# A change to a kernel

A Trainium2 kernel in raw Bass. Each change is traced through the code before it is run; then its result is given, and at the end why.

## The inputs

The reference program's inputs, by name, type and shape:

~~~text
x: float32 [4, 512, 512]
ctx_1024: float32 [4, 512, 256]
L0_xattn_Wq: float32 [128, 256]
L0_xattn_bq: float32 [128]
L0_xattn_Wk: float32 [128, 256]
L0_xattn_bk: float32 [128]
L0_ffn_ln1_w: float32 [512]
L0_ffn_ln2_w: float32 [512]
L0_ffn_wq: float32 [512, 2048]
L0_ffn_wk: float32 [512, 2048]
L0_ffn_wv: float32 [512, 2048]
L0_ffn_wo: float32 [2048, 512]
L0_ffn_gate_w: float32 [16, 512]
L0_ffn_eg_w: float32 [16, 352, 512]
L0_ffn_eu_w: float32 [16, 352, 512]
L0_ffn_ed_w: float32 [16, 512, 352]
L0_ffn_sg_w: float32 [704, 512]
L0_ffn_su_w: float32 [704, 512]
L0_ffn_sd_w: float32 [512, 704]
~~~

## The kernel

This version passes the check below. Parts that the changes do not touch are left out, as marked.

~~~python
import math
from contextlib import ExitStack
import concourse.bass as bass
from concourse import mybir
F32 = mybir.dt.float32
F32R = mybir.dt.float32r
BF16 = mybir.dt.bfloat16
I32 = mybir.dt.int32
U32 = mybir.dt.uint32
ALU = mybir.AluOpType
ACT = mybir.ActivationFunctionType
AX = mybir.AxisListType
P = 128
NB = 4
S = 512
D = 512
DC = D // P
C = 256
CC = C // P
ST = S // P
T = NB * S
TT = T // P
# ... lines 23 to 25 left out
E = 16
TOPK = 6
I = 352
NSH = 2
NE = E + NSH
IT = [(0, 128), (128, 128), (256, 96)]
UNITS = (T * TOPK + E * (P - 1)) // P
GU, DN = 2 * DC * I, len(IT) * D
# ... lines 34 to 39 stand in the diff
assert NE * EW <= CHUNKS * CH and HP_CHUNKS % 2 == 0
LN_EPS = 1e-5
RMS_EPS = 1e-6
MASKED = -1e30
SCALE = float(HD) ** -0.5
ONE = 1
def matmul3(nc, out, lhs, rhs, start, stop):
# ... lines 47 to 49 left out
def high_qk(nc, qkT, corner, m, bank):
    w, scale = slice(P if m == 0 else 0, S), SCALE if m == 0 else 1.0
    nc.scalar.mul(corner[:, m, :], bank[:, 0:P], scale)
    return nc.scalar.mul(qkT[0][:, m, w], bank[:, w], scale)
def low_qk(nc, qkT, m, bank):
    w = slice(P if m == 0 else 0, S)
# ... lines 56 to 63 left out
def placing(nc, slab):
    place = [slab]
    def at(name, shape, dt=F32):
        t = nc.alloc_sbuf_tensor_at(name, shape, dt, offset=place[0])
        place[0] += 4 * math.prod(shape[1:])
        return t
    return at
def constants(nc, sem, ident, causal, neg_half, eps):
    made = sem("const_made")
    with nc.Block() as block:
        @block.gpsimd
        def _(pool):
            nc.gpsimd.memset(ident[:], 0.0).then_inc(made, 1)
            nc.gpsimd.memset(causal[:], 0.0).then_inc(made, 1)
            nc.gpsimd.memset(neg_half[:], -0.5).then_inc(made, 1)
            nc.gpsimd.memset(eps[:, 0, :], LN_EPS).then_inc(made, 1)
            nc.gpsimd.memset(eps[:, 1, :], RMS_EPS).then_inc(made, 1)
            pool.wait_ge(made, 5)
            nc.gpsimd.affine_select(out=ident[:], in_=ident[:], compare_op=ALU.not_equal, fill=1.0, base=0,
                                    pattern=[[-1, P]], channel_multiplier=1).then_inc(made, 1)
            nc.gpsimd.affine_select(out=causal[:], in_=causal[:], compare_op=ALU.is_ge, fill=MASKED, base=0,
                                    pattern=[[-1, P]], channel_multiplier=1).then_inc(made, 1)
def cross_attention(nc, sem, ps, ident, neg_half, eps, HS, hT, slab, x, ctxT, wqkT, bqk, ln1, spill,
                    next_raw, next_w, ld_next, next_wqk, qkT, corner):
    with ExitStack() as ctx:
        sb = lambda name, shape, dt=F32: ctx.enter_context(nc.sbuf_tensor(name, shape, dt))
        at = placing(nc, slab)
        space = [at(f"space1_{s}", [P, (ST + 1) * S], F32R) for s in ("hi", "lo")]
        prob = at("prob1", [P, ST, S])
        xT = [at(f"xT_{s}", [P, ST, S], F32R) for s in ("hi", "lo")]
        w_raw = at("wqk_raw", [P, 2, CC, P])
# ... lines 95 to 111 left out
        ps_qk, ps_e = ps[0:2], ps[2:4] + ps[0:2]
        ps_t = ps_m = ps[4:8]
        ld_w, ld_b, ld_x, ld_f = sem("ld_w"), sem("ld_b"), [sem(f"ld_x{u}") for u in range(2)], [sem(f"ld_f{u}") for u in range(2)]
# ... lines 115 to 132 left out
        def _(sp):
            sp.dma_start(w_raw[:], wqkT).then_inc(ld_w, 16)
            sp.dma_start(X[0][:], x[0]).then_inc(ld_x[0], 16)
            sp.dma_start(ln1b[:], ln1.partition_broadcast(P)).then_inc(ld_b, 16)
            sp.dma_start(feat[1][:], ctxT[1]).then_inc(ld_f[1], 16)
            sp.dma_start(X[1][:], x[1]).then_inc(ld_x[1], 16)
            for raw, src, landed in zip(next_raw, next_w, ld_next):
                sp.dma_start(raw, src).then_inc(landed, 16)
            for n in range(NB):
# ... lines 142 to 149 left out
                sp.dma_start(spill[n], X[u][:]).then_inc(spilled[u], 16)
                if n + 2 < NB:
                    sp.wait_ge(spilled[u], 16)
                    sp.wait_ge(act_hs, ST * (n + 1))
                    sp.dma_start(X[u][:], x[n + 2]).then_inc(ld_x[u], 16)
# ... lines 155 to 157 left out
        def _(pool):
            done = [0]
            def step(out, a, b, op):
                done[0] += 1
                nc.gpsimd.tensor_tensor(out, a, b, op).then_inc(pool_c, 1)
                pool.wait_ge(pool_c, done[0])
            def deviation(k, ready):
                step(rstd[:, k, :], mv[:, k, :, 1], eps[:, 0, :], ALU.add)
                step(rstd[:, k, :], rstd[:, k, :], neg_half[:, 0:ST], ALU.pow)
                step(shift[:, k, :], mv[:, k, :, 0], neg_half[:, 0:ST], ALU.mult)
# ... lines 168 to 176 left out
            for n in range(NB):
# ... lines 178 to 185 left out
                nc.gpsimd.tensor_tensor(rms[:], rms[:], neg_half[:, 0:ST], ALU.pow).then_inc(pool_x1, 1)
        @block.tensor
        def _(pe):
            def transposed(src, i, k):
                if k >= ST:
                    pe.wait_ge(dve_t, k - ST + 1)
                for j in range(ST):
                    last = nc.tensor.transpose(ps_t[i][:, j * P:(j + 1) * P], src[:, i, j * P:(j + 1) * P], ident[:])
                last.then_inc(pe_t, 1)
# ... lines 195 to 313 left out
        def _(dve):
            def statistics(n):
                dve.wait_ge(ld_x[n % 2], 16 * (n // 2 + 1))
# ... lines 317 to 384 left out
def self_attention(nc, sem, ps, ident, causal, HS, hT, slab, raw, ld_raw, wqk_0, qkT, corner, wqk, wv, wo, whole, split_w):
    STEPS = 2 * NB
    VG = TT // 2
    with ExitStack() as ctx:
        sb = lambda name, shape, dt=F32: ctx.enter_context(nc.sbuf_tensor(name, shape, dt))
        counters, count = counting(sem)
        at = placing(nc, slab)
# ... lines 392 to 413 left out
        first = [0, P, 2 * P, 3 * P]
        v_split = lambda v: slice(3 * (v // 2) + 2 * (v % 2), 3 * (v // 2) + 2 + v % 2)
        v_width = lambda v: slice(0, 2 * HD * (2 - v % 2))
        pool_hi, pool_lo, pool_0 = count("pool_hi"), count("pool_lo"), sem("pool_0")
# ... lines 418 to 422 left out
        dve_ri, pe_w, dve_acc = count("dve_ri"), count("pe_w"), count("dve_acc")
# ... lines 424 to 434 left out
        def _(sp):
# ... lines 436 to 439 left out
            def store_chunk(g, c, more=True):
                k, turn = c % 2, HP_CHUNKS // 2 * g + c // 2
                sp.wait_ge(chunk_low, ONE + HP_CHUNKS * g + c + 1)
                columns = bass.ds(CH * (HP_CHUNKS * g + c), CH)
                sp.dma_start(split_w[0][:, columns], chunk_hi[k][:].bitcast(F32)).then_inc(chunk_stored[k], 16)
                sp.dma_start(split_w[1][:, columns], chunk_raw[k][:]).then_inc(chunk_stored[k], 16)
                sp.wait_ge(chunk_stored[k], 32 * turn + 32)
# ... lines 447 to 464 left out
        def _(pool):
# ... lines 466 to 471 left out
            def split_chunk(g, c):
                k, turn = c % 2, HP_CHUNKS // 2 * g + c // 2
                pool.wait_ge(ld_chunk[k], 16 * turn + 16)
# ... lines 475 to 480 left out
            nc.gpsimd.memset(zero[:], 0.0).then_inc(pool_0, 1)
            pool.wait_ge(pool_0, 1)
            pool.wait_ge(ld_raw[1], 16)
            split(1, flat_v, 0)
            for buf in oT + wo_s:
                nc.gpsimd.memset(buf[:].bitcast(F32), 0.0).then_inc(pool_0, 1)
            for buf in pT:
                nc.gpsimd.memset(buf[:].bitcast(F32), 0.0).then_inc(pool_0, 1)
            nc.gpsimd.memset(rinv[:], 0.0).then_inc(pool_0, 1)
            def pair(g, last=False):
                for job in range(LAST_JOBS if last else JOBS):
# ... lines 492 to 494 left out
                    elif job == 1:
                        pool.wait_ge(pe_w, ONE + ST * (STEPS * g + 1))
                    elif job == 2:
                        pool.wait_ge(pe_qk, ONE + 2 * STEPS * g + 2 * NB)
                    else:
                        pool.wait_ge(pe_qk, ONE + 2 * STEPS * g + 2 * STEPS)
# ... lines 501 to 509 left out
        def _(pe):
# ... lines 511 to 519 left out
            pe.wait_ge(pool_0, 1)
            def pair(g, last=False):
                pe.wait_ge(pool_lo, ONE + JOBS * g + EARLY)
                for v in range(VG):
                    if v < 2:
                        pe.wait_ge(dve_qk, ONE + 2 * STEPS * g + v + 1)
# ... lines 526 to 533 left out
                for s in range(STEPS):
# ... lines 535 to 537 left out
                    more = s + 1 < STEPS or not last
# ... lines 539 to 548 left out
                    if s == 0:
                        pe.wait_ge(pool_0, 8)
# ... lines 551 to 561 left out
                    for k, i in enumerate(TILES):
                        if k < 2:
                            pe.wait_ge(dve_acc, ONE + ST * n + 3 + k)
# ... lines 565 to 590 left out
            pe.wait_ge(dve_o, ONE + STEPS * HP)
# ... lines 592 to 594 left out
        def _(act):
# ... lines 596 to 598 left out
            act.wait_ge(pool_0, 1)
            def pair(g, last=False):
# ... lines 601 to 605 left out
                for s in range(STEPS):
                    n = STEPS * g + s
                    if s == 0:
                        act.wait_ge(pool_0, 8)
# ... lines 610 to 614 left out
                    more = s + 1 < STEPS or not last
# ... lines 616 to 632 left out
        def _(dve):
# ... lines 634 to 641 left out
            def add_output(s, n):
                dve.wait_ge(dve_ri, ONE + n)
                dve.wait_ge(dve_acc, ONE + ST * n)
                for i in range(ST):
# ... lines 646 to 648 left out
                    nc.vector.scalar_tensor_tensor(out=hs, in0=ps_w[i][:], scalar=rinv[:, (s - 1) % 2, i:i + 1],
                                                   in1=hs, op0=ALU.mult, op1=ALU.add).then_inc(dve_acc, 1)
            dve.wait_ge(pool_0, 1)
            def pair(g, last=False):
# ... lines 653 to 656 left out
                for s in range(STEPS):
                    n = STEPS * g + s
                    more = s + 1 < STEPS or not last
                    if s == 0:
                        dve.wait_ge(pool_0, 8)
# ... lines 662 to 687 left out
def normed_again(nc, sem, ps, ident, neg_half, eps, HS, hT, logits, rows, pad_rows, ln2, gateT, spill, warm, split_w):
    NG = TT // ST
    with ExitStack() as ctx:
# ... lines 691 to 705 left out
        stored, padded = [sem(f"rows_stored{u}") for u in range(2)], sem("rows_padded")
# ... lines 707 to 713 left out
        def _(sp):
            sp.dma_start(ln2b[:], ln2.partition_broadcast(P)).then_inc(ld_g, 16)
            sp.wait_ge(pool_z, 2)
            sp.dma_start(gate[:, :, 0:E], gateT).then_inc(ld_g, 16)
            for u in range(2):
                sp.dma_start(x1[u][:], spill[u]).then_inc(ld_x1[u], 16)
            for half in range(2):
                sp.dma_start(warm[:, half * EW:half * EW + GU].bitcast(F32), split_w[half][:, 0:GU]).then_inc(ld_w, 16)
            for pad in pad_rows:
                sp.dma_start(pad, zeros[:]).then_inc(padded, 16)
            for g in range(NG):
                sp.wait_ge(dve_h, ST * (g + 1))
                sp.dma_start(rows[g], norm[g % 2][:]).then_inc(stored[g % 2], 16)
                if g + 2 < NG:
                    sp.wait_ge(pool_a, ST * (g + 1))
                    sp.dma_start(x1[g % 2][:], spill[g + 2]).then_inc(ld_x1[g % 2], 16)
            for u in range(2):
                sp.wait_ge(stored[u], 16 * (NG // 2))
# ... lines 732 to 734 left out
        def _(pool):
            done = [0]
            def step(out, a, b, op):
                done[0] += 1
                nc.gpsimd.tensor_tensor(out, a, b, op).then_inc(pool_c, 1)
                pool.wait_ge(pool_c, done[0])
            def inverse_rms(g):
# ... lines 742 to 746 left out
                step(ms[:], ms[:], eps[:, 1, :], ALU.add)
                nc.gpsimd.tensor_tensor(rms[:, u, :], ms[:], neg_half[:, 0:ST], ALU.pow).then_inc(pool_r, 1)
# ... lines 749 to 753 left out
            for g in range(NG):
# ... lines 755 to 757 left out
                for i in range(ST):
                    row = slice((ST * g + i) * D, (ST * g + i + 1) * D)
                    pool.wait_ge(dve_h, ST * g + i + 1)
                    nc.gpsimd.tensor_tensor(HS[:, row], HS[:, row], x1[g % 2][:, i, :], ALU.add).then_inc(pool_a, 1)
        @block.tensor
        def _(pe):
            def expert_logits(g):
# ... lines 765 to 769 left out
                for c in range(DC):
                    last = matmul3(nc, ps_l[g % 2][:], [w[:, c, :] for w in gate_s],
                                   [h[:, c, g * S:(g + 1) * S] for h in hT], c == 0, c == DC - 1)
                last.then_inc(pe_l, 1)
            def logits_by_token(g):
# ... lines 775 to 777 left out
                for i in range(ST):
                    last = nc.tensor.transpose(ps_lt[g % 2][:, i * P:(i + 1) * P], logT[:, i * P:(i + 1) * P], ident[:])
                last.then_inc(pe_lt, 1)
            for g in range(NG):
                for i in range(ST):
# ... lines 783 to 785 left out
                    for j in range(DC):
                        last = nc.tensor.transpose(ps_t[i][:, j * P:(j + 1) * P], norm[g % 2][:, i, j * P:(j + 1) * P], ident[:])
# ... lines 788 to 793 left out
        def _(act):
            def logits_out(g):
                act.wait_ge(pe_lt, g + 1)
                nc.scalar.copy(logits[:, g * ST:(g + 1) * ST, :],
                               ps_lt[g % 2][:].rearrange("p (t e) -> p t e", e=P)[:, :, 0:E]).then_inc(act_lt, 1)
            def sums_of_squares(g):
                for i in range(ST):
                    if g + i:
                        act.wait_ge(act_sq, ST * g + i)
                    nc.scalar.activation(squares[:], HS[:, (ST * g + i) * D:(ST * g + i + 1) * D], ACT.Square,
# ... lines 804 to 808 left out
            for g in range(NG):
                for i in range(ST):
                    act.wait_ge(pe_t, ST * g + i + 1)
                    nc.scalar.copy(hT[0][:, :, (ST * g + i) * P:(ST * g + i + 1) * P],
# ... lines 813 to 821 left out
        def _(dve):
            for g in range(NG):
# ... lines 824 to 826 left out
                if g >= 2:
                    dve.wait_ge(stored[g % 2], 16)
                    dve.wait_ge(pe_t, ST * (g - 1))
                for i in range(ST):
                    nc.vector.scalar_tensor_tensor(out=norm[g % 2][:, i, :], in0=HS[:, (ST * g + i) * D:(ST * g + i + 1) * D],
                                                   scalar=rms[:, g % 2, i:i + 1], in1=ln2b[:], op0=ALU.mult,
                                                   op1=ALU.mult).then_inc(dve_h, 1)
                if g == 0:
                    dve.wait_ge(act_g, 1)
                    nc.vector.tensor_tensor(gate_s[1][:], gate[:], gate_s[0][:].bitcast(F32), ALU.subtract).then_inc(dve_g, 1)
                for i in range(ST):
                    w = slice((ST * g + i) * P, (ST * g + i + 1) * P)
                    dve.wait_ge(act_t, ST * g + i + 1)
# ... lines 840 to 846 stand in the diff
    with ExitStack() as ctx:
        sb = lambda name, shape, dt=F32: ctx.enter_context(nc.sbuf_tensor(name, shape, dt))
        at = placing(nc, slab + 4 * WARM)
        gate_up = lambda w: w.rearrange("p (m c i) -> p m c i", m=2, c=DC)
        wgu_1 = [at(f"wgu_1{s}", [P, GU], F32R) for s in ("hi", "lo")]
        wgu_s = [[gate_up(warm[:, half * EW:half * EW + GU]) for half in range(2)], [gate_up(w[:]) for w in wgu_1]]
        wdn_s = [sb(f"wdn_{s}", [P, NI, D], F32R) for s in ("hi", "lo")]
        hh = [[sb(f"hh_{k}{s}", [P, NI, S], F32R) for s in ("hi", "lo")] for k in range(2)]
        silu = sb("silu", [P, S])
        prod = sb("prod", [P, S])
        free = [w[:].rearrange("p h n -> p (h n)") for w in first_rows]
        by_token = lambda k: free[0][:, k * TT * E:(k + 1) * TT * E].rearrange("p (t e) -> p t e", e=E)
        ex, sel, *acc = (by_token(k) for k in range(4))
        pos = logits
        tmp = sb("tmp", [P, TT, E])
        sel16 = sb("sel16", [P, TT, E], BF16)
        before = sb("before", [P, P], BF16)
# ... lines 864 to 885 left out
        ps_g, ps_u, ps_d, ps_r, ps_c = ps[0:2], ps[2:4], ps[4:6], ps[6], ps[7]
        ps_table = ps_c
        ps_unit = ps_r[0:1, 0:2 * P].rearrange("p (a n) -> p a n", a=2)
        def place_of(k):
            n = 3 + (k + 1) // 7
            return n, (k + 1) % 7
        at_slot = {place_of(k): k for k in range(BATCHES)}
# ... lines 893 to 903 stand in the diff
        def _(sp):
            def load_down(k):
                for half in range(2):
                    sp.dma_start(wdn_s[half][:].rearrange("p c n -> p (c n)").bitcast(F32),
                                 split_w[half][:, k * EW + GU:(k + 1) * EW]).then_inc(ld_dn, 16)
            def load_ring(half, columns):
                first = NSH * EW
                sp.dma_start(ring[:, half * EW + columns.start:half * EW + columns.stop].bitcast(F32),
                             split_w[half][:, first + columns.start:first + columns.stop]).then_inc(ld_ring, 16)
            load_down(0)
            for half in range(2):
                sp.dma_start(wgu_1[half][:].bitcast(F32), split_w[half][:, EW:EW + GU]).then_inc(ld_gu, 16)
            sp.wait_ge(pe_u, NI * NBLK)
            load_ring(0, slice(0, EW))
            load_ring(1, slice(0, GU))
            sp.wait_ge(pe_d, ST * NBLK)
            load_down(1)
# ... lines 921 to 937 stand in the diff
            nc.gpsimd.iota(count[:], pattern=[[1, P]], base=0, channel_multiplier=0,
                           allow_small_or_imprecise_dtypes=True).then_inc(pool_0, 1)
            nc.gpsimd.iota(token[:], pattern=[[P, TT]], base=1, channel_multiplier=1,
                           allow_small_or_imprecise_dtypes=True).then_inc(pool_0, 1)
            nc.gpsimd.iota(spare[:], pattern=[[0, 1]], base=T + 1, channel_multiplier=1,
                           allow_small_or_imprecise_dtypes=True).then_inc(pool_0, 1)
            nc.gpsimd.memset(step_of[:], float(2 * EW)).then_inc(pool_0, 1)
            pool.wait_ge(pool_0, 5)
            nc.gpsimd.memset(step_of[:].rearrange("p (a b) -> p a b", b=3)[:, :, 2:3], -float(4 * EW)).then_inc(pool_0, 1)
            nc.gpsimd.affine_select(out=before[:], in_=ones[:], compare_op=ALU.is_gt, fill=0.0, base=0,
                                    pattern=[[1, P]], channel_multiplier=-1).then_inc(pool_0, 1)
            pool.wait_ge(dve_r, PACKED)
            for k in range(BATCHES):
                if k:
                    pool.wait_ge(pe_table, k)
                for b in range(RING):
                    r, t = divmod(RING * k + b, TT)
                    nc.gpsimd.tensor_scalar(in_lane[b][:], count[:], lane[:, t, r:r + 1], None, ALU.is_equal).then_inc(pool_lane, 1)
# ... lines 956 to 964 stand in the diff
                k = after_slot.get((n, slot))
                if k is None:
                    return
                pe.wait_ge(pool_lane, RING * (k + 1))
                pe.wait_ge(dve_column, RING * (k + 1))
                for b in range(RING):
# ... lines 971 to 973 left out
            def down(n):
                if n % NBLK == 0:
                    pe.wait_ge(ld_dn, 32 * (n // NBLK + 1))
                pe.wait_ge(dve_h, NI * (n + 1))
                for i in range(ST):
                    if ST * n + i >= 2:
                        pe.wait_ge(dve_acc, ST * n + i - 1)
                    for c, (_, w) in enumerate(IT):
                        last = matmul3(nc, ps_d[i % 2][:], [h[0:w, c, i * P:(i + 1) * P] for h in hh[n % 2]],
                                       [x[0:w, c, :] for x in wdn_s], c == 0, c == NI - 1)
                    last.then_inc(pe_d, 1)
                    into_table(n + 1, NI + i)
            for n in range(STEPS):
# ... lines 987 to 989 left out
                for c, (i0, w) in enumerate(IT):
                    q = NI * n + c
                    if q >= 2:
                        pe.wait_ge(dve_p, q - 1)
                    for m, bank in enumerate((ps_g[q % 2], ps_u[q % 2])):
                        for j in range(DC):
                            last = matmul3(nc, bank[0:w, :], [x[:, m, j, i0:i0 + w] for x in wgu_s[k]],
                                           [h[:, j, blk * S:(blk + 1) * S] for h in hT], j == 0, j == DC - 1)
                        last.then_inc((pe_g, pe_u)[m], 1)
                    into_table(n, c)
                if n >= 1:
                    down(n - 1)
                if n == 3:
                    pe.wait_ge(dve_unit, 1)
                    for a in range(2):
                        last = nc.tensor.matmul(ps_unit[:, a, :], unit[:, a:a + 1], ident[:], start=True, stop=True)
                    last.then_inc(pe_unit, 1)
                if n == 1:
                    pe.wait_ge(dve_r, PICKED)
                    pe.wait_ge(pool_0, 7)
                    chosen = sel16[:].rearrange("p t e -> p (t e)")
                    nc.tensor.matmul(ps_r[:, 0:TT * E], before[:], chosen, start=True, stop=True)
                    nc.tensor.matmul(ps_c[:, 0:TT * E], ones[:], chosen, start=True, stop=True).then_inc(pe_r, 1)
            down(STEPS - 1)
        @block.scalar
        def _(act):
            act.wait_ge(dve_r, LOGITS)
            nc.scalar.activation(ex[:], tmp[:], ACT.Exp).then_inc(act_e, 1)
            for n in range(STEPS):
                for c, (_, w) in enumerate(IT):
                    q = NI * n + c
# ... lines 1021 to 1023 left out
                    nc.scalar.activation(silu[0:w, :], ps_g[q % 2][0:w, :], ACT.Silu).then_inc(act_s, 1)
                    act.wait_ge(dve_p, q + 1)
                    nc.scalar.copy(hh[n % 2][0][0:w, c, :], prod[0:w, :]).then_inc(act_h, 1)
        @block.vector
        def _(dve):
            done = [0]
            def step(ins):
                done[0] += 1
                ins.then_inc(dve_c, 1)
                dve.wait_ge(dve_c, done[0])
            def running(a, b, src, axis, size):
                at = lambda x, lo, hi: x[:, lo:hi, :] if axis == 1 else x[:, :, lo:hi]
                dist = 1
                while dist < size:
                    step(nc.vector.tensor_copy(at(a, 0, dist), at(src, 0, dist)))
                    step(nc.vector.tensor_tensor(at(a, dist, size), at(src, dist, size), at(src, 0, size - dist), ALU.add))
# ... lines 1040 to 1042 left out
            def logits_less_maximum():
                step(nc.vector.tensor_reduce(mx[:], logits[:], AX.X, ALU.max))
                nc.vector.tensor_tensor(tmp[:], logits[:], wide(mx[:]), ALU.subtract).then_inc(dve_r, 1)
# ... lines 1046 to 1105 left out
            def unit_tables():
                dve.wait_ge(pe_unit, 1)
                nc.vector.tensor_copy(expert_of[:], ps_unit[:, 0, 0:UNITS])
                nc.vector.tensor_copy(base_of[:], ps_unit[:, 1, 0:UNITS])
# ... lines 1110 to 1123 left out
            dve.wait_ge(pool_0, 7)
            logits_less_maximum()
            for n in range(STEPS):
                for c, (_, w) in enumerate(IT):
                    q = NI * n + c
                    dve.wait_ge(act_s, q + 1)
                    dve.wait_ge(pe_u, q + 1)
                    if q:
                        dve.wait_ge(dve_h, q)
                    nc.vector.tensor_tensor(prod[0:w, :], ps_u[q % 2][0:w, :], silu[0:w, :], ALU.mult).then_inc(dve_p, 1)
                    dve.wait_ge(act_h, q + 1)
                    nc.vector.tensor_tensor(hh[n % 2][1][0:w, c, :], prod[0:w, :],
# ... lines 1136 to 1148 left out
                if n >= 1:
                    if n > 1:
                        dve.wait_ge(dve_acc, ST * (n - 1))
                    for i in range(ST):
                        add_down(nc, dve, n - 1, i, HS, ps_d, pe_d, dve_acc, NBLK)
                        if n == 2:
                            pack(1 + i)
                        columns(n, NI + i)
                if n == 0:
# ... lines 1158 to 1164 stand in the diff
            step(nc.vector.tensor_scalar(empty, empty, spare[:], None, ALU.mult))
            nc.vector.scalar_tensor_tensor(out=token_of[:], in0=empty, scalar=-1.0, in1=ps_table[:, 0:UNITS],
                                           op0=ALU.add, op1=ALU.add).then_inc(dve_tt, 1)
            step(nc.vector.tensor_copy(weight_of[:], ps_table[:, P:P + UNITS]))
            nc.vector.tensor_tensor(weight_of[:], ps_table[:, 2 * P:2 * P + UNITS], weight_of[:], ALU.add).then_inc(dve_tt, 1)
            dve.wait_ge(dve_acc, ST * (STEPS - 1))
            for i in range(ST):
                add_down(nc, dve, STEPS - 1, i, HS, ps_d, pe_d, dve_acc, NBLK)
def add_down(nc, dve, n, i, HS, ps_d, pe_d, dve_acc, NBLK):
    t = n % NBLK * ST + i
    dve.wait_ge(pe_d, ST * n + i + 1)
# ... lines 1176 to 1190 stand in the diff
        sb("ring_rest", [P, SLOTS * 2 * EW - WARM - 2 * GU], F32R)
        xT = [[sb(f"xT5_{q}{s}", [P, DC, P], F32R) for s in ("hi", "lo")] for q in range(2)]
        hT = [sb(f"hT5_{s}", [P, NI, P], F32R) for s in ("hi", "lo")]
        silu = sb("silu5", [P, I])
        prod = sb("prod5", [P, NI * P])
        y = [sb(f"y{q}", [P, D]) for q in range(2)]
        gidx = [sb(f"gidx{q}", [P, 1], U32) for q in range(2)]
        sidx = [sb(f"sidx{q}", [P, 1], U32) for q in range(2)]
        carry = sb("carry5", [P, 1])
        ps_g, ps_u, ps_x, ps_h, ps_d = ps[0], ps[1], ps[2:4], ps[4], ps[5:7]
        pool_c, pool_0, dve_0 = count("pool_c5"), sem("pool_05"), sem("dve_05")
        pe_x, act_x, dve_x = count("pe_x"), count("act_x"), count("dve_x")
        pe_g, pe_u, act_s, dve_p = count("pe_g5"), count("pe_u5"), count("act_s5"), count("dve_p5")
        pe_h, act_h, dve_h = count("pe_h5"), count("act_h5"), count("dve_h5")
        pe_d, dve_y, dve_i = count("pe_d5"), count("dve_y"), count("dve_i")
# ... lines 1206 to 1211 stand in the diff
                    sp.wait_ge(pe_d, ONE + done)
                sp.wait_ge(ld_ring, LOADED + PER_EXPERT * (e - 1))
                for half in range(2):
                    for k in range(PIECES):
                        at, source = (e % SLOTS * 2 + half) * EW + k * PIECE, (NSH + e) * EW + k * PIECE
                        sp.dma_start(ring[:, at:at + PIECE].bitcast(F32), split_w[half][:, source:source + PIECE]).then_inc(ld_ring, 16)
            sp.wait_ge(ld_ring, LOADED + PER_EXPERT * (E - 1))
        @block.gpsimd
        def _(pool):
            def gather(q):
                nc.gpsimd.indirect_dma_start(xg[q][:, 0, :], None, rows, bass.IndirectOffsetOnAxis(ap=gidx[q][:], axis=0),
                                             bounds_check=T + P - 1, oob_is_err=True).then_inc(ld_x[q], 16)
            def scatter(q):
                nc.gpsimd.indirect_dma_start(out, bass.IndirectOffsetOnAxis(ap=sidx[q][:], axis=0), y[q][:], None,
                                             bounds_check=T + P - 1, oob_is_err=True,
                                             compute_op=ALU.add).then_inc(added, 16)
# ... lines 1228 to 1266 stand in the diff
            def weights(at, columns, size):
                return [ring[:, bass.ds(at + (half * EW + columns), size)] for half in range(2)]
            def down(at, n, q, weighed=True):
                if weighed:
                    pe.wait_ge(dve_y, ONE + n - 1)
                pe.wait_ge(dve_h, ONE + n + 1)
                for c in range(NI):
                    last = matmul3(nc, ps_d[q][:], [h[:, c, :] for h in hT], weights(at, GU + c * D, D), c == 0, c == NI - 1)
                last.then_inc(pe_d, 1)
            def expert(n):
                return pe.value_load(expert_of[0:1, bass.ds(n, 1)], min_val=0, max_val=E - 1)
            def gate_up(at, expert, n, q):
                pe.wait_ge(ld_ring, PER_EXPERT * expert + LOADED)
                pe.wait_ge(dve_x, ONE + n + 1)
                for m, (bank, done) in enumerate(((ps_g, pe_g), (ps_u, pe_u))):
                    for j in range(DC):
                        last = matmul3(nc, bank[:, 0:I], [x[:, j, :] for x in xT[q]], weights(at, (m * DC + j) * I, I),
                                       j == 0, j == DC - 1)
                    last.then_inc(done, 1)
            def products(n):
                pe.wait_ge(dve_p, ONE + n + 1)
# ... lines 1288 to 1317 stand in the diff
                act.wait_ge(pe_x, ONE + n + 1)
                nc.scalar.copy(xT[q][0][:], ps_x[q][:].rearrange("p (j t) -> p j t", j=DC)).then_inc(act_x, 1)
            def step(n, q, more=True):
                act.wait_ge(pe_g, ONE + n + 1)
# ... lines 1322 to 1339 stand in the diff
                dve.wait_ge(act_x, ONE + n + 1)
                nc.vector.tensor_tensor(xT[q][1][:], ps_x[q][:].rearrange("p (j t) -> p j t", j=DC),
                                        xT[q][0][:].bitcast(F32), ALU.subtract).then_inc(dve_x, 1)
            def weigh(n, q):
                dve.wait_ge(added, FIRST + 16 * (n - 1))
                nc.vector.tensor_copy(sidx[q][:], token_of[:, bass.ds(n, 1)])
# ... lines 1346 to 1373 stand in the diff
        sb = lambda name, shape, dt=F32: ctx.enter_context(nc.sbuf_tensor(name, shape, dt))
        sem = lambda name: ctx.enter_context(nc.semaphore(name))
        spill = nc.dram_tensor("x1_spill", [NB, P, ST, D], F32, kind="Internal").ap()
        rows = nc.dram_tensor("normed_rows", [T + P, D], F32, kind="Internal").ap()
        tiled = lambda a: a[0:T, :].rearrange("(b t p) n -> b p t n", p=P, b=NB)
        pads = lambda a: [a[T + k * P:T + (k + 1) * P, :] for k in range(1)]
        ident = sb("ident", [P, P])
        causal = sb("causal", [P, P])
        neg_half = sb("neg_half", [P, ST])
        eps = sb("eps", [P, 2, ST])
        ps = [ctx.enter_context(nc.psum_tensor(f"ps{k}", [P, 512], F32)) for k in range(8)]
        constants(nc, sem, ident, causal, neg_half, eps)
        split_w = nc.dram_tensor("split_weights", [2, P, CHUNKS * CH], F32, kind="Internal").ap()
        token_of = sb("token_of", [P, UNITS], U32)
        weight_of = sb("weight_of", [P, UNITS])
        expert_of = sb("expert_of", [1, UNITS], I32)
        base_of = sb("base_of", [1, UNITS], I32)
# ... lines 1391 to 1397 stand in the diff
        warm = nc.alloc_sbuf_tensor_at("warm", [P, WARM], F32R, offset=slab)
        with ExitStack() as stream:
            HS = stream.enter_context(nc.sbuf_tensor("HS", [P, TT * D], F32))
            hT = [stream.enter_context(nc.sbuf_tensor(f"hT_{s}", [P, DC, T], F32R)) for s in ("hi", "lo")]
            with ExitStack() as early:
                wqk_0 = [early.enter_context(nc.sbuf_tensor(f"wqk_0{s}", [P, 1024], F32R))[:] for s in ("hi", "lo")]
                qkT = [early.enter_context(nc.sbuf_tensor(f"qkT_{s}", [P, 2, S], F32R)) for s in ("hi", "lo")]
                corner = nc.alloc_sbuf_tensor_at("corner", [P, 2, P], F32, offset=slab + 4 * (WARM + 2 * GU - 2 * P))
                raw = [w[:].rearrange("p h n -> p (h n)") for w in xg]
                ld_raw = [sem(f"ld_raw{r}") for r in range(2)]
                cross_attention(nc, sem, ps, ident, neg_half, eps, HS, hT, slab, x, ctxT, wqkT, bqk, ln1, spill,
                                raw, (wqk[0], wv[0]), ld_raw, wqk_0, qkT, corner)
# ... lines 1410 to 1421 stand in the diff
    from concourse.bass_utils import run_bass_kernel_spmd
    a = {k: np.asarray(v) for k, v in inputs.items()}
    w = lambda name: a["L0_ffn_" + name]
    chunks = lambda m: m.reshape(-1, P, m.shape[-1]).transpose(1, 0, 2)
    experts_of = lambda e, s: np.concatenate([w(e), w(s).reshape(NSH, I, D)])
    down = np.concatenate([w("ed_w").transpose(0, 2, 1), w("sd_w").T.reshape(NSH, I, D)])
    down = np.concatenate([down, np.zeros((NE, len(IT) * P - I, D), np.float32)], axis=1)
    gu = np.stack([experts_of("eg_w", "sg_w"), experts_of("eu_w", "su_w")], axis=1)
    qk = np.stack([w("wq").reshape(DC, P, H, HD), w("wk").reshape(DC, P, H, HD)])
    gu = gu.transpose(0, 1, 3, 2).reshape(NE, 2, DC, P, I).transpose(3, 0, 1, 2, 4).reshape(P, NE, GU)
    whole = np.concatenate([gu, down.reshape(NE, len(IT), P, D).transpose(2, 0, 1, 3).reshape(P, NE, DN)], axis=2)
    whole = np.concatenate([whole[:, E:NE], whole[:, 0:E]], axis=1).reshape(P, NE * EW)
    whole = np.concatenate([whole, np.zeros((P, (CHUNKS + 2) * CH - NE * EW), np.float32)], axis=1)
    cycled = lambda m: np.concatenate([m, m[0:1]])
    arrays = {
        "x": a["x"].reshape(NB, ST, P, D).transpose(0, 2, 1, 3),
        "ctxT": a["ctx_1024"].transpose(0, 2, 1).reshape(NB, CC, P, S).transpose(0, 2, 1, 3),
        "wqkT": np.stack([chunks(a["L0_xattn_Wq"].T), chunks(a["L0_xattn_Wk"].T)], axis=1),
        "bqk": np.stack([a["L0_xattn_bq"], a["L0_xattn_bk"]], axis=1),
        "ln1": w("ln1_w"),
        "ln2": w("ln2_w"),
# ... lines 1443 to 1445 left out
        "gateT": chunks(w("gate_w").T),
# ... lines 1447 to 1451 left out
    out = nc.dram_tensor("out", (T + P, D), F32, kind="ExternalOutput").ap()
    program(nc, *args, out)
    r = run_bass_kernel_spmd(nc, [arrays], core_ids=[0])
    return r.results[0]["out"][0:T].reshape(NB, S, D)
~~~

## The check

Each version is built for the chip and then run in the instruction-level simulator with its race detector on. The run must end, and the outputs must be finite and agree with the reference within bounds. A version can fail by a data race, a semaphore race, a deadlock, NaN or inf, wrong values, a read of memory that it has not written, or a refusal by the build. The simulator fills memory that was never written with NaN and refuses most reads of bytes that still belong to an earlier tile. The race detector takes semaphore waits and drains, with what follows from them, as order. Queue order serves between TensorE's matmuls and transposes, except in the row-tile case below; on another engine it does not order a compute instruction's write after an earlier compute instruction's read, whatever the distance. It also counts as data races, when nothing orders them, two engines on one PSUM bank and 32-partition quadrant, reads included; two matmuls from different row tiles of one tiling mode into one bank and quadrant; and two Pool instructions in which different Q7 cores both read or both write the same 16 partitions, the cores being counted from each operand's start partition. A wait on an engine's compute instruction covers its earlier compute instructions. Most reads of SBUF or PSUM bytes last written under another tensor's name are refused, padding included.

## Change 1, to the kernel above

~~~diff
--- before.py
+++ after.py
@@ -34,6 +34,7 @@
 EW = GU + DN
 WARM = EW + GU
 SLOTS = 3
+EARLY_UNITS = 4
 CH = 512
 HP_CHUNKS = 20
 CHUNKS = HP * HP_CHUNKS
@@ -840,7 +841,7 @@
                     nc.vector.tensor_tensor(hT[1][:, :, w], ps_t[i][:].rearrange("p (j t) -> p j t", j=DC),
                                             hT[0][:, :, w].bitcast(F32), ALU.subtract).then_inc(dve_t, 1)
 def shared_expert(nc, sem, ps, ident, HS, hT, logits, token_of, weight_of, expert_of, base_of, ends_of,
-                  slab, warm, ring, split_w, out, pad_out, first_rows, rows, ld_rows, ld_ring, added, begin):
+                  slab, warm, ring, split_w, out, stored, first_rows, rows, ld_rows, ld_ring, added, begin):
     NBLK = T // S
     STEPS = NSH * NBLK
     NI = len(IT)
@@ -893,11 +894,10 @@
         after_slot = {place_of(k + 1): k for k in range(BATCHES)}
         ld_dn, ld_gu, pool_0 = sem("ld_dn4"), sem("ld_gu4"), sem("pool_04")
         pe_g, pe_u, act_s, dve_p, act_h, dve_h = (sem(k) for k in ("pe_g", "pe_u", "act_s", "dve_p", "act_h4", "dve_h4"))
-        pe_d, dve_acc, stored = sem("pe_d"), sem("dve_acc4"), sem("stored")
+        pe_d, dve_acc = sem("pe_d"), sem("dve_acc4")
         dve_r, dve_c, act_e, pe_r = sem("dve_r"), sem("dve_c"), sem("act_e"), sem("pe_r")
         pool_lane, dve_column, pe_table, dve_tt = (sem(k) for k in ("pool_lane", "dve_column", "pe_table", "dve_tt"))
         dve_unit, pe_unit = sem("dve_unit"), sem("pe_unit")
-        dve_z = sem("dve_z4")
         LOGITS, PICKED, PACKED = 1, 2, 3
         block = ctx.enter_context(nc.Block())
         @block.sync
@@ -921,17 +921,12 @@
             for b in range(NB - 1):
                 sp.wait_ge(dve_acc, ST * (STEPS - NB + b + 1))
                 sp.dma_start(out[b], HS[:, b * ST * D:(b + 1) * ST * D].rearrange("p (t n) -> p t n", n=D)).then_inc(stored, 16)
+            sp.wait_ge(pe_u, NI * STEPS)
+            load_ring(1, slice(GU, EW))
             for i in range(ST):
                 t = TT - ST + i
                 sp.wait_ge(dve_acc, ST * (STEPS - 1) + i + 1)
-                if i == 0:
-                    sp.wait_ge(pe_u, NI * STEPS)
-                    load_ring(1, slice(GU, EW))
                 sp.dma_start(out[NB - 1][:, i, :], HS[:, t * D:(t + 1) * D]).then_inc(stored, 16)
-            sp.wait_ge(dve_z, 1)
-            for pad in pad_out:
-                sp.dma_start(pad, silu[:]).then_inc(stored, 16)
-            sp.wait_ge(stored, 16 * (NB - 1 + ST + len(pad_out)))
         @block.gpsimd
         def _(pool):
             nc.gpsimd.memset(ones[:], 1.0).then_inc(pool_0, 1)
@@ -956,9 +951,10 @@
             for k in range(begin.shape[-1]):
                 nc.gpsimd.dma_start(begin[:, k:k + 1], ident[:, 0:1]).then_inc(added, 16)
             pool.wait_ge(dve_tt, 1)
-            for q, (buf, landed) in enumerate(zip(first_rows, ld_rows)):
-                nc.gpsimd.indirect_dma_start(buf[:, 0, :], None, rows, bass.IndirectOffsetOnAxis(ap=token_of[:, q:q + 1], axis=0),
-                                             bounds_check=T + P - 1, oob_is_err=True).then_inc(landed, 16)
+            for u in range(EARLY_UNITS):
+                nc.gpsimd.indirect_dma_start(first_rows[u % 2][:, u // 2, :], None, rows,
+                                             bass.IndirectOffsetOnAxis(ap=token_of[:, u:u + 1], axis=0),
+                                             bounds_check=T + P - 1, oob_is_err=True).then_inc(ld_rows[u % 2], 16)
         @block.tensor
         def _(pe):
             def into_table(n, slot):
@@ -1158,7 +1154,6 @@
                     pick()
                 elif n == 1:
                     total = count_tokens()
-            nc.vector.memset(silu[:], 0.0).then_inc(dve_z, 1)
             dve.wait_ge(pe_table, BATCHES)
             empty = tmp[:].rearrange("p t e -> p (t e)")[:, 0:UNITS]
             step(nc.vector.tensor_scalar(empty, ps_table[:, 0:UNITS], 0.0, None, ALU.is_equal))
@@ -1176,15 +1171,16 @@
     hs = HS[:, t * D:(t + 1) * D]
     nc.vector.tensor_tensor(hs, ps_d[i % 2][:], hs, ALU.add).then_inc(dve_acc, 1)
 def routed_experts(nc, sem, ps, ident, token_of, weight_of, expert_of, base_of, ends_of, rows, ring, xg, ld_x, ld_ring,
-                   added, begin, split_w, out):
+                   added, begin, stored, split_w, out):
     NI = len(IT)
     PIECES = 8
     PIECE = EW // PIECES
     LOADED, PER_EXPERT = 48, 16 * 2 * PIECES
     assert EW % PIECES == 0
-    TURNS = (UNITS - 3) // 2
-    assert UNITS == 2 * TURNS + 3
+    TURNS = (UNITS - 5) // 2
+    assert UNITS == 2 * TURNS + 5
     FIRST = 16 * begin.shape[-1]
+    STORED = 16 * (NB - 1 + ST)
     with ExitStack() as ctx:
         sb = lambda name, shape, dt=F32: ctx.enter_context(nc.sbuf_tensor(name, shape, dt))
         counters, count = counting(sem)
@@ -1206,6 +1202,7 @@
         block = ctx.enter_context(nc.Block())
         @block.sync
         def _(sp):
+            sp.wait_ge(stored, STORED)
             for e in range(1, E):
                 if e >= SLOTS:
                     done = sp.value_load(ends_of[0:1, e - SLOTS:e - SLOTS + 1], min_val=0, max_val=UNITS)
@@ -1228,39 +1225,41 @@
             def take_waits(done):
                 pool.wait_ge(pool_c, ONE + done)
                 nc.gpsimd.tensor_tensor(carry[:], ident[:, 0:1], ident[:, 0:1], ALU.add).then_inc(pool_c, 1)
-            def step(n, q, scatters=True, gathers=True):
+            def step(m, q, scatters=True, gathers=True):
                 if gathers:
-                    pool.wait_ge(dve_i, ONE + n + 1)
-                    pool.wait_ge(pe_x, ONE + n + 1)
-                    take_waits(2 * n)
+                    pool.wait_ge(dve_i, ONE + m - 1)
+                    pool.wait_ge(pe_x, ONE + m + 1)
+                    take_waits(2 * m - 4)
                     gather(q)
                 if scatters:
-                    pool.wait_ge(dve_y, ONE + n - 1)
-                    pool.wait_ge(added, FIRST + 16 * (n - 2))
+                    pool.wait_ge(dve_y, ONE + m - 2)
+                    pool.wait_ge(added, FIRST + 16 * (m - 3))
                 if gathers:
-                    take_waits(2 * n + 1)
+                    take_waits(2 * m - 3)
                 if scatters:
-                    scatter(q)
+                    scatter(1 - q)
             for counter in counters:
                 nc.gpsimd.sem_inc(counter, ONE)
             nc.gpsimd.memset(carry[:], 0.0).then_inc(pool_0, 1)
-            nc.gpsimd.memset(prod[:], 0.0).then_inc(pool_0, 1)
+            nc.gpsimd.memset(prod[:, I:NI * P], 0.0).then_inc(pool_0, 1)
             pool.wait_ge(pool_0, 2)
             pool.wait_ge(added, FIRST)
-            for n in range(2):
-                step(n, n, scatters=False)
-            with pool.Fori(1, TURNS) as g:
+            for m in range(2, 4):
+                if m == 3:
+                    pool.wait_ge(stored, STORED)
+                step(m, m % 2, scatters=m > 2)
+            with pool.Fori(2, TURNS + 1) as g:
                 for q in range(2):
                     step(2 * g + q, q)
-            for n in range(2 * TURNS, UNITS + 2):
-                step(n, n % 2, gathers=n + 2 < UNITS)
+            for m in range(2 * TURNS + 2, UNITS + 3):
+                step(m, m % 2, gathers=m + 2 < UNITS)
             pool.wait_ge(added, FIRST + 16 * UNITS)
         @block.tensor
         def _(pe):
-            def transposed(n, q):
-                pe.wait_ge(ld_x[q], 16 * n)
+            def transposed(landed, q, half=0):
+                pe.wait_ge(ld_x[q], 16 * landed)
                 for j in range(DC):
-                    last = nc.tensor.transpose(ps_x[q][:, j * P:(j + 1) * P], xg[q][:, 0, j * P:(j + 1) * P], ident[:])
+                    last = nc.tensor.transpose(ps_x[q][:, j * P:(j + 1) * P], xg[q][:, half, j * P:(j + 1) * P], ident[:])
                 last.then_inc(pe_x, 1)
             def base(n):
                 return pe.value_load(base_of[0:1, bass.ds(n, 1)], min_val=0, max_val=(SLOTS - 1) * 2 * EW)
@@ -1288,30 +1287,29 @@
                 for c in range(NI):
                     last = nc.tensor.transpose(ps_h[:, c * P:(c + 1) * P], prod[:, c * P:(c + 1) * P], ident[:])
                 last.then_inc(pe_h, 1)
-            def step(n, turn, q, before=2):
-                transposed(turn + 1 + q, 1 - q)
-                if before:
-                    previous = base(n - 1)
-                following, its_expert = base(n + 1), expert(n + 1)
-                if before:
-                    down(previous, n - 1, 1 - q, before > 1)
+            def step(n, turn, q, half=0, rows=True, following=True, weighed=True):
+                if rows:
+                    transposed(turn + 2, q, half)
+                own = base(n)
+                if following:
+                    at, its_expert = base(n + 1), expert(n + 1)
                 products(n)
-                gate_up(following, its_expert, n + 1, 1 - q)
+                if following:
+                    gate_up(at, its_expert, n + 1, 1 - q)
+                down(own, n, q, weighed)
+            pe.wait_ge(pool_0, 1)
+            for q in range(2):
+                transposed(EARLY_UNITS // 2, q)
+            first, its_expert = base(0), expert(0)
+            gate_up(first, its_expert, 0, 0)
             pe.wait_ge(pool_0, 2)
-            first, its_expert = base(0), expert(0)
-            transposed(1, 0)
-            gate_up(first, its_expert, 0, 0)
             for n in range(2):
-                step(n, 0, n, before=n)
-            with pe.Fori(1, TURNS) as g:
+                step(n, 0, n, half=1, weighed=False)
+            with pe.Fori(1, TURNS + 1) as g:
                 for q in range(2):
                     step(2 * g + q, g, q)
-            for q in range(2):
-                step(2 * TURNS + q, TURNS, q)
-            previous, last = base(UNITS - 2), base(UNITS - 1)
-            down(previous, UNITS - 2, 1)
-            products(UNITS - 1)
-            down(last, UNITS - 1, 0)
+            for n in range(2 * TURNS + 2, UNITS):
+                step(n, n // 2, n % 2, rows=n + 2 < UNITS, following=n + 1 < UNITS)
         @block.scalar
         def _(act):
             def high_rows(n, q):
@@ -1322,18 +1320,18 @@
                 act.wait_ge(dve_p, ONE + n)
                 nc.scalar.activation(silu[:], ps_g[:, 0:I], ACT.Silu).then_inc(act_s, 1)
                 if more:
-                    high_rows(n + 1, 1 - q)
+                    high_rows(n + 2, q)
                 act.wait_ge(pe_h, ONE + n + 1)
                 nc.scalar.copy(hT[0][:], ps_h[:, 0:NI * P].rearrange("p (c t) -> p c t", c=NI)).then_inc(act_h, 1)
-            act.wait_ge(pool_0, 2)
-            high_rows(0, 0)
+            for q in range(2):
+                high_rows(q, q)
             for n in range(2):
                 step(n, n)
-            with act.Fori(1, TURNS) as g:
+            with act.Fori(1, TURNS + 1) as g:
                 for q in range(2):
                     step(2 * g + q, q)
-            for n in range(2 * TURNS, UNITS):
-                step(n, n % 2, more=n + 1 < UNITS)
+            for n in range(2 * TURNS + 2, UNITS):
+                step(n, n % 2, more=n + 2 < UNITS)
         @block.vector
         def _(dve):
             def low_rows(n, q):
@@ -1346,28 +1344,28 @@
                 dve.wait_ge(pe_d, ONE + n + 1)
                 nc.vector.tensor_scalar(y[q][:], ps_d[q][:], weight_of[:, bass.ds(n, 1)], None, ALU.mult).then_inc(dve_y, 1)
             def step(n, q, before=True, gathers=True, more=True):
-                if gathers:
-                    nc.vector.tensor_copy(gidx[q][:], token_of[:, bass.ds(n + 2, 1)]).then_inc(dve_i, 1)
                 dve.wait_ge(act_s, ONE + n + 1)
                 dve.wait_ge(pe_u, ONE + n + 1)
                 nc.vector.tensor_tensor(prod[:, 0:I], ps_u[:, 0:I], silu[:], ALU.mult).then_inc(dve_p, 1)
-                if more:
-                    low_rows(n + 1, 1 - q)
                 if before:
                     weigh(n - 1, 1 - q)
+                if more:
+                    low_rows(n + 2, q)
+                if gathers:
+                    nc.vector.tensor_copy(gidx[q][:], token_of[:, bass.ds(n + 4, 1)]).then_inc(dve_i, 1)
                 dve.wait_ge(act_h, ONE + n + 1)
                 nc.vector.tensor_tensor(hT[1][:], ps_h[:, 0:NI * P].rearrange("p (c t) -> p c t", c=NI),
                                         hT[0][:].bitcast(F32), ALU.subtract).then_inc(dve_h, 1)
-            dve.wait_ge(pool_0, 2)
             dve.wait_ge(added, FIRST)
-            low_rows(0, 0)
+            for q in range(2):
+                low_rows(q, q)
             for n in range(2):
                 step(n, n, before=n > 0)
             with dve.Fori(1, TURNS) as g:
                 for q in range(2):
                     step(2 * g + q, q)
             for n in range(2 * TURNS, UNITS):
-                step(n, n % 2, gathers=n + 2 < UNITS, more=n + 1 < UNITS)
+                step(n, n % 2, gathers=n + 4 < UNITS, more=n + 2 < UNITS)
             weigh(UNITS - 1, (UNITS - 1) % 2)
 def program(nc, x, ctxT, wqkT, bqk, ln1, ln2, wqk, wv, wo, gateT, whole, out):
     with ExitStack() as ctx:
@@ -1391,7 +1389,7 @@
         ends_of = sb("ends_of", [1, E], I32)
         xg = [sb(f"xg{q}", [P, 2, D]) for q in range(2)]
         begin = sb("begin", [P, 3])
-        ld_xg, ld_ring, added = [sem(f"ld_xg{q}") for q in range(2)], sem("ld_ring"), sem("added")
+        ld_xg, ld_ring, added, stored = [sem(f"ld_xg{q}") for q in range(2)], sem("ld_ring"), sem("added"), sem("stored")
         reserved = sb("slab", [P, WARM + 2 * GU], F32R)
         slab = nc.sbuf_base - 4 * math.prod(reserved.shape[1:])
         ring = nc.alloc_sbuf_tensor_at("ring", [P, SLOTS * 2 * EW], F32R, offset=slab)
@@ -1410,12 +1408,12 @@
                 self_attention(nc, sem, ps, ident, causal, HS, hT, slab, raw, ld_raw, wqk_0, qkT, corner, wqk, wv, wo,
                                whole, split_w)
             logits = stream.enter_context(nc.sbuf_tensor("logits", [P, TT, E], F32))
-            normed_again(nc, sem, ps, ident, neg_half, eps, HS, hT, logits, tiled(rows), pads(rows), ln2, gateT, spill,
+            normed_again(nc, sem, ps, ident, neg_half, eps, HS, hT, logits, tiled(rows), pads(rows) + pads(out), ln2, gateT, spill,
                          warm, split_w)
             shared_expert(nc, sem, ps, ident, HS, hT, logits, token_of, weight_of, expert_of, base_of, ends_of,
-                          slab, warm, ring, split_w, tiled(out), pads(out), xg, rows, ld_xg, ld_ring, added, begin)
+                          slab, warm, ring, split_w, tiled(out), stored, xg, rows, ld_xg, ld_ring, added, begin)
         routed_experts(nc, sem, ps, ident, token_of, weight_of, expert_of, base_of, ends_of, rows, ring, xg, ld_xg, ld_ring,
-                       added, begin, split_w, out)
+                       added, begin, stored, split_w, out)
 def kernel(**inputs):
     import numpy as np
     import concourse.bacc as bacc
~~~

### Trace

1. The hunks in order:
- Constants: `EARLY_UNITS = 4`.
- `shared_expert` signature: takes semaphore `stored` instead of `pad_out`; its local `stored` and `dve_z` go.
- Shared SP queue: `load_ring(1, slice(GU, EW))` moves out of the loop of the last four stores, ahead of its first `dve_acc` wait; the pad stores and the final `stored` wait go.
- Shared Pool queue: four early gathers into both halves of `xg[0]`, `xg[1]`, on `ld_rows[u % 2]`.
- Shared DVE queue: the memset of `silu` goes.
- `routed_experts`: TURNS and STORED; SP waits for `stored`.
- Routed Pool queue: steps renumbered as m, gather of unit m+2, scatter of unit m-3; narrower memset of `prod`.
- Routed PE: transposes run two units ahead; `down(n)` moves into step n.
- Routed ACT and DVE: rows of unit n+2 go into the same `xT[q]`; `gidx` holds unit n+4; `pool_0` waits removed.
- `program`: `stored` is made there; `pads(out)` joins the pads of `normed_again`.

2. Counts. T=2048, so UNITS = (12288+2032)//128 = 111 and TURNS = 53, with 2*53+5 = 111, so the assert holds. The old `Fori(1, 54)` followed by a tail from 108 shows an exclusive end.
- PE and ACT: n = 0, 1, then 2..107, then 108..110.
- DVE: 0, 1, then 2..105, then 106..110.
- Pool: m = 2, 3, then 4..107, then 108..113.
- Gathers cover unit m+2 = 4..110, scatters m-3 = 0..110, `high_rows` and `low_rows` 0..110, and `gidx` 4..110. The last Pool wait, FIRST+16*111, matches 111 scatters. No unit is lost.

3. Do the gather numbers match? Early gathers bring each `ld_x[q]` to 32, and `transposed(2, q)` waits 32 before reading half 0. At n=0 and 1, half 1 holds units 2 and 3, also under 32. At n=2, g=1, the wait is 48, which is unit 4, the third on `ld_x[0]`. At n=108, turn 54, it is 16*56, and unit 110 is number 56 of its parity. Two DMAs share the semaphore in flight, against which the Trainium skill's DMA page warns when a wait asks for only part. Here the first wait asks for all 32, and unit 4 is issued only after `pe_x` reaches ONE+3. No partial count is taken for a whole one.

4. Does the early gather overwrite live routing data? `ex, sel, *acc` fill all 1024 columns of `free[0]`, so half 1 is `acc`, newly overwritten. Pool waits `dve_tt` 1, whose instruction follows every routing step on DVE. After it, DVE only forms `weight_of` from `ps_table` and runs `add_down`. PE's table reads are ahead of `dve.wait_ge(pe_table, BATCHES)`, and the Pool lane work ahead of those. What else lives in `free[1]` is in left-out lines; the printed users all finish before that same wait. The order of `dve_tt` covers them.

5. Can the moved `load_ring` hit weights still read? It writes ring elements EW+GU = 7168 to 8704, over `wgu_1hi` at WARM = 7168. `sp.wait_ge(pe_u, NI * STEPS)` is met by the last gate-up matmul, and PE completes matmuls in program order. That PE work does not depend on the later SP instructions, so the earlier wait forms no cycle. LOADED remains three loads, 48.

6. HS is now possibly still being stored when its block ends. What lands on it? The slab is 12800 elements, then HS takes 8192. `ring_rest` is 26112-7168-5632 = 13312 elements from the slab's end, so ring covers HS and part of `hT`; the other routed tensors start beyond it, over the old `hT`. Only ring loads touch HS, and they are SP DMAs behind `sp.wait_ge(stored, STORED)`. STORED = 16*7 = 112, which is three block stores plus four tile stores, all increments there are. The old `hT` was last read by gate-up matmuls, which DVE's last `add_down` follows.

7. Can a scatter add to `out` before its base is stored? Unit 0 is scattered at m=3, after `pool.wait_ge(stored, STORED)`. The pad rows are zeroed in `normed_again`, with shape [P, D] as for `rows`; the wait on `padded` is in left-out lines, and the loop is already general in `pad_rows`. Nothing printed contradicts it.

8. Pool step numbers. At m=2: `dve_i` ≥ ONE+1 (unit 4's index, DVE step 0) and `pe_x` ≥ ONE+3 (units 0 to 2 read). `take_waits(0)` and `take_waits(1)` start at 0 as `pool_c` does. At m=50: index count 49 is DVE step 48, unit 52; `pe_x` 51 means unit 50 has left `xg[0]` half 0; scatter is unit 47 from `y[1]`, with `dve_y` 48 and `added` for 47 earlier scatters. Is `gidx[q]` rewritten under a gather? DVE step n runs `low_rows(n + 2, q)` first, which waits `act_x`, behind `pe_x`, behind `ld_x` of unit n+2, the previous user. The gather has landed.

9. ACT now writes `xT[q]` of unit n+2 where gate-up of unit n read. Its wait `pe_g` n+1 leaves the up matmuls running. Is that a race? `high_rows(n + 2, q)` also waits `pe_x` ≥ ONE+n+3. That transpose starts PE step n, after `gate_up(n)` in step n-1 or the prologue, so it covers the up matmuls. DVE's low half follows `act_x`. Closed by `act.wait_ge(pe_x, ONE + n + 1)` with n+2 in it.

10. PSUM banks.
- `ps_x[q]`: rewritten by the transpose of n+2 after `gate_up(n)` waited `dve_x` n+1, and `dve_x` follows ACT's read.
- `ps_g`, `ps_u`: `gate_up(n + 1)` follows `products(n)`, which waited `dve_p` n+1.
- `ps_h`: `products(n)` follows `down(n - 1)`, which waited `dve_h` n.
- `ps_d[q]`: `down(n)` waits `dve_y` ONE+n-1, the weighing of n-2; at n=0 and 1 the bank has no earlier user, so `weighed=False` is sound.
- `hT` in SBUF: ACT waits `pe_h` n+1, after `down(n - 1)` on PE.

11. Removed `pool_0` waits. `prod` columns 0..351 are written by DVE and 352..383 by Pool, so they are disjoint; PE waits `pool_0` 2 before the first `products`. Can the ONE increments mix with work increments? Pool raises every counter before the `carry` memset, PE waits `pool_0` 1 before its first transpose, ACT waits on `pe_x`, and DVE waits on `act_x`. Every working increment therefore comes after the ONE of its own counter. DVE's wait on `added` FIRST concerns earlier DMAs. The value 1 is the first memset, since both are from Pool in order.

12. Deadlock, middle n=50. PE transposes 52 (gather at Pool m=50, needing DVE step 48), then products(50) from DVE's `dve_p`, gate-up 51 (low rows 51 from DVE step 49), then down(50) from `dve_h` 51. DVE after `prod` weighs 49, whose down ended PE step 49, and whose `added` wait is unit 47, Pool m=50, needing `dve_y` 48 from DVE step 48. Low rows 52 then need only PE's first act in this step. ACT has high rows 52 before `pe_h` 51, which matches PE. Ring loads wait for `pe_d` of expert e-3; gate-up of n+1 preceded down of n in the old order also, so that dependence is not tightened. No cycle.

13. Weighing: no fault is found. The riskiest new access is the ring load over HS with stores in flight, closed by `sp.wait_ge(stored, STORED)`; next is the `xT[q]` rewrite, closed by the `pe_x` wait. The remaining doubt is in left-out lines: the `padded` wait and the contents of `free[1]`. The forecast is that the version passes.

Verdict before the run: it passes the check (chance of passing: 86 in 100).

### Result

The version passed the check. It also gave the right result on a Trainium2 chip.

## Why change 1 passed

A near version failed with a semaphore race:

~~~text
SemaphoreRace: Activation (I-10158) waits for semaphore $224 pe_x >= 2, which can be met by Pool (I-8518) (incremented it to 1), PE (I-8674) (incremented it to 2) and also by PE (I-8674) (incremented it to 2), PE (I-8679) (incremented it to 3): on hardware the wait may pass after either.
~~~

From that version to this one:

~~~diff
--- before.py
+++ after.py
@@ -1298,4 +1298,5 @@
                     gate_up(at, its_expert, n + 1, 1 - q)
                 down(own, n, q, weighed)
+            pe.wait_ge(pool_0, 1)
             for q in range(2):
                 transposed(EARLY_UNITS // 2, q)
~~~

The place most likely to break is the offset start of the counters. Pool runs `nc.gpsimd.sem_inc(counter, ONE)` on every counter, then the `carry` memset raises `pool_0`. The change lets PE transpose two units up front with `transposed(EARLY_UNITS // 2, q)`, each raising `pe_x`, and it drops the `pool_0` waits of ACT and DVE.

The near version lacks only `pe.wait_ge(pool_0, 1)`. In it, nothing puts Pool's ONE before PE's first increments. ACT's first wait, `act.wait_ge(pe_x, ONE + n + 1)` with n = 0, is `pe_x >= 2`. The message says Pool I-8518 with PE I-8674 can meet it, or PE I-8674 with PE I-8679. The rule, where all increments are equal as here, is that an increment which a wait does not count must be ordered after the wait or after the increments that it counts; here PE I-8679 is ordered after neither the wait nor Pool's increment.

With the line, PE starts after the `carry` memset, which stands behind all the `sem_inc` calls on Pool, so 2 can only mean ONE plus the first transpose. ACT's first work waits on `pe_x` and DVE's on `act_x`, so the one PE wait covers them as well.

Among the other reuses, `xT[q]` closes by `pe_x` and `act_x`, `ps_x[q]` by `dve_x`, `ps_g` and `ps_u` by `dve_p`, `ps_h` by `dve_h`, `ps_d[q]` by `dve_y`, and HS by `sp.wait_ge(stored, STORED)`. The simulator and a chip run both passed.

The trace in hindsight. Step 11 decided it: it asks whether the ONE increments can mix with work increments and closes on PE's wait for `pool_0` 1, the line the near version lacks. Step 13 ranks the ring load over HS and the `xT[q]` rewrite as riskiest, without naming this start. Recounted: UNITS 111, TURNS 53, landed 48 for unit 4 and 16*56 for unit 110, STORED 112, ring columns 7168 to 8704. Steps 4 and 7 rested partly on left-out lines, the other contents of `free[1]` and the `padded` wait; the pass settles both for the checker, and the right result on the chip agrees.

To carry over. When a change moves counted work earlier or drops start-up waits, and counters begin with an increment from another engine, check that each counter's first working increment is ordered after that starting increment, directly or through a chain of waits, or else that every increment which a wait does not count is ordered after that wait or after the increments that it counts.
